# A change to a kernel

A Trainium2 kernel in raw Bass for eight cores. Each change is traced through the code before it is run; then its result is given, and at the end why.

## The inputs

From the reference program:

~~~python
kernel_name = 'mk_recurrent_d1_jaxref_2048_06e6ce'
~~~

The reference program's inputs, by name, type and shape, before any split over the cores:

~~~text
L0_attn_x: float32 [4, 4096, 2048]
L0_attn_Wq: float32 [2048, 2048]
L0_attn_Wk: float32 [2048, 2048]
L0_attn_Wv: float32 [2048, 2048]
L0_attn_Wo: float32 [2048, 2048]
L0_ffn_shared_w1: float32 [2, 2048, 1408]
L0_ffn_shared_b1: float32 [2, 1408]
L0_ffn_shared_w2: float32 [2, 1408, 2048]
L0_ffn_shared_b2: float32 [2, 2048]
L0_ffn_routed_w1: float32 [16, 2048, 1408]
L0_ffn_routed_b1: float32 [16, 1408]
L0_ffn_routed_w2: float32 [16, 1408, 2048]
L0_ffn_routed_b2: float32 [16, 2048]
L0_ffn_centroids: float32 [16, 2048]
L0_ffn_bias: float32 [16]
~~~

## The kernel

This version passes the check below. Parts that the changes do not touch are left out, as marked.

~~~python
import numpy as np
import ml_dtypes
from contextlib import ExitStack
import concourse.bass as bass
import concourse.mybir as mybir
from concourse.bass_utils import run_bass_kernel_spmd
F32 = mybir.dt.float32
BF16 = mybir.dt.bfloat16
I32 = mybir.dt.int32
AF = mybir.ActivationFunctionType
ALU = mybir.AluOpType
AX = mybir.AxisListType
D = 2048
DC = 16
T = 2048
HALO = 512
TK = 2560
NT = 16
NTA = 20
H = 16
DH = 128
FF = 1408
FCN = 11
NE = 18
NR = 16
KR = 4
SCALE = float(128 ** -0.5)
EPS = 1e-5
BT = 128
NBK = (T * KR + NR * (BT - 1)) // BT
# ... lines 31 to 36 stand in the diff
    def __init__(self, nc, ctx):
        self.nc, self.ctx = nc, ctx
        self.h = {}
        self.c = {}
    def sem(self, name):
        if name not in self.h:
            self.h[name] = self.ctx.enter_context(self.nc.semaphore(name))
            self.c[name] = 0
        return self.h[name]
    def inc(self, name, instr, k):
        instr.then_inc(self.sem(name), k)
        self.c[name] += k
    def n(self, name):
        return self.c.get(name, 0)
def bc(ap, dims):
    return bass.AP(ap.tensor, ap.offset, [list(ap.ap[0])] + [list(d) for d in dims])
def build_program():
    nc = bass.Bass("TRN2", target_bir_lowering=False)
    x_own = nc.dram_tensor("x_own", [T, D], F32, kind="ExternalInput").ap()
    x_halo = nc.dram_tensor("x_halo", [HALO, D], F32, kind="ExternalInput").ap()
# ... lines 57 to 65 stand in the diff
    b2h = nc.dram_tensor("b2h", [NE, D], F32, kind="ExternalInput").ap()
    cenh = nc.dram_tensor("cenT", [128, DC * 16], F32, kind="ExternalInput").ap()
    gbh = nc.dram_tensor("gbias", [1, 16], F32, kind="ExternalInput").ap()
    cosh = nc.dram_tensor("cosf", [128, TK], F32, kind="ExternalInput").ap()
    sinh = nc.dram_tensor("sinf", [128, TK], F32, kind="ExternalInput").ap()
    p128h = nc.dram_tensor("p128", [128, 128], F32, kind="ExternalInput").ap()
    idh = nc.dram_tensor("iden", [128, 128], F32, kind="ExternalInput").ap()
    maskh = nc.dram_tensor("masksb", [128, 25 * 128], F32, kind="ExternalInput").ap()
    uph = nc.dram_tensor("upper", [128, 128], F32, kind="ExternalInput").ap()
    rch = nc.dram_tensor("rconst", [128, 16 + NK + NBK + 1], F32, kind="ExternalInput").ap()
    tokh = nc.dram_tensor("tokid", [128, NT], I32, kind="ExternalInput").ap()
    outh = nc.dram_tensor("out", [T, D], F32, kind="ExternalOutput").ap()
    qt_d = nc.dram_tensor("qt_d", [NT * 128, H * 128], BF16, kind="Internal").ap()
    kt_d = nc.dram_tensor("kt_d", [NTA * 128, H * 128], BF16, kind="Internal").ap()
    v_d = nc.dram_tensor("v_d", [TK, D], BF16, kind="Internal").ap()
    s_d = nc.dram_tensor("s_d", [T, D], BF16, kind="Internal").ap()
    xnr_d = nc.dram_tensor("xnr_d", [T, D], BF16, kind="Internal").ap()
# ... lines 83 to 91 stand in the diff
    L = Ledger(nc, gctx)
    PH = L.sem("ph")
    pno = [0]
    idenb = gctx.enter_context(nc.sbuf_tensor("idenb", [128, 128], BF16))
    p128b = gctx.enter_context(nc.sbuf_tensor("p128b", [128, 128], BF16))
    stats = gctx.enter_context(nc.sbuf_tensor("stats", [128, NTA, 2], F32))
    ones2 = gctx.enter_context(nc.sbuf_tensor("ones2", [128, 128], BF16))
    gate = gctx.enter_context(nc.sbuf_tensor("gate", [128, KR, NT], F32))
    slot_i = gctx.enter_context(nc.sbuf_tensor("slot_i", [128, KR, NT], I32))
    epsb = gctx.enter_context(nc.sbuf_tensor("epsb", [128, 1], F32))
    sF = ExitStack()
# ... lines 103 to 108 stand in the diff
    sA = ExitStack()
    xnT = sA.enter_context(nc.sbuf_tensor("xnT", [128, DC, T], BF16))
    sB = ExitStack()
    xnTh = sB.enter_context(nc.sbuf_tensor("xnTh", [128, DC, HALO], BF16))
    cosf = sB.enter_context(nc.sbuf_tensor("cosf_s", [128, TK], F32))
    sinf = sB.enter_context(nc.sbuf_tensor("sinf_s", [128, TK], F32))
    sC = ExitStack()
    iden32 = sC.enter_context(nc.sbuf_tensor("iden32", [128, 128], F32))
    cenT = sC.enter_context(nc.sbuf_tensor("cenT_s", [128, DC, 16], F32))
    ones1 = sC.enter_context(nc.sbuf_tensor("ones1", [1, 128], F32))
    gbias = sC.enter_context(nc.sbuf_tensor("gbias_s", [1, 16], F32))
    bplane = sC.enter_context(nc.sbuf_tensor("bplane", [128, 16], F32))
    upb = sC.enter_context(nc.sbuf_tensor("upb", [128, 128], BF16))
    rcon = sC.enter_context(nc.sbuf_tensor("rcon", [128, 16 + NK + NBK + 1], F32))
    tokid = sC.enter_context(nc.sbuf_tensor("tokid_s", [128, NT], I32))
    sgr = sC.enter_context(nc.sbuf_tensor("sgr", [128, NT, 16], F32))
    block = gctx.enter_context(nc.Block())
    def barrier(names):
        pno[0] += 1
        @block.sync
        def _(sy):
            for s in names:
                sy.wait_ge(L.sem(s), L.n(s))
            sy.sem_inc(PH, 1)
# ... lines 133 to 148 stand in the diff
        p128s = p0.enter_context(nc.sbuf_tensor("p128s", [128, 128], F32))
        ups = p0.enter_context(nc.sbuf_tensor("ups", [128, 128], F32))
        psbp = p0.enter_context(nc.psum_tensor("psbp", [128, 16], F32))
        @block.sync
        def _(sy):
            for dst, src in [(iden32, idh), (gbias, gbh), (b232, b2h), (p128s, p128h),
                             (ups, uph), (rcon, rch), (tokid, tokh)]:
                i = sy.dma_start(out=dst[:], in_=src)
                L.inc("c_dma", i, 16)
            i = sy.dma_start(out=cenT[:], in_=cenh.rearrange("p (dc j) -> p dc j", dc=DC))
            L.inc("c_dma", i, 16)
            for j in range(2):
                i = sy.dma_start(out=b1s[:, j, :], in_=b1t[j * 128:(j + 1) * 128, :])
                L.inc("c_dma", i, 16)
        @block.gpsimd
        def _(g):
            g.wait_ge(L.sem("c_dma"), L.n("c_dma"))
            g.memset(ones1[:], 1.0)
            g.memset(ones2[:], 1.0)
            g.memset(GTb[:], 1.0)
            g.memset(epsb[:], EPS)
            g.tensor_copy(out=idenb[:], in_=iden32[:])
# ... lines 171 to 185 left out
    def xnT_sl(tt, dc, lo=0, hi=128):
        if tt < 4:
            return xnTh[:, dc, tt * 128 + lo:tt * 128 + hi]
        return xnT[:, dc, (tt - 4) * 128 + lo:(tt - 4) * 128 + hi]
    def xnT_grp(dc, g):
        if g == 0:
            return xnTh[:, dc, :]
        return xnT[:, dc, (g - 1) * 512:g * 512]
    with ExitStack() as p1:
        xb = [p1.enter_context(nc.sbuf_tensor(f"xb{i}", [128, D], F32)) for i in range(3)]
        xn32 = [p1.enter_context(nc.sbuf_tensor(f"xn32_{i}", [128, D], F32)) for i in range(3)]
        xnT32 = [p1.enter_context(nc.sbuf_tensor(f"xnT32_{i}", [128, DC, 128], F32))
# ... lines 198 to 204 left out
        def _(sy):
            prol(sy)
            for tt in range(NTA):
                if tt >= 3:
                    sy.wait_ge(L.sem("p1_xn"), tt - 2)
                src = x_halo[tt * 128:(tt + 1) * 128, :] if tt < 4 else \
                    x_own[(tt - 4) * 128:(tt - 3) * 128, :]
                i = sy.dma_start(out=xb[tt % 3][:], in_=src)
                L.inc(f"p1_xd{tt % 3}", i, 16)
        @block.gpsimd
        def _(g):
            prol(g)
            for ot in range(NT):
# ... lines 218 to 224 left out
                precast(g, min(ot, PC_LN), min(ot + 1, PC_LN))
        @block.scalar
        def _(s):
            prol(s)
            def evacuate(tt):
# ... lines 230 to 233 left out
                for b in range(4):
                    s.wait_ge(L.sem("p1_tr"), 4 * tt + b + 1)
                    dst = xnT32[ot % 2][:, 4 * b:4 * b + 4, :] if ot >= 0 else \
                        xnTh[:, 4 * b:4 * b + 4, tt * 128:(tt + 1) * 128]
                    i = s.copy(out=dst, in_=pst[b][:])
# ... lines 239 to 253 left out
        def _(v):
            prol(v)
            def normalise(tt):
# ... lines 257 to 259 left out
                v.drain()
# ... lines 261 to 265 left out
                i = v.tensor_scalar(out=xn32[tt % 3][:], in0=xb[tt % 3][:],
                                    scalar1=stats[:, tt, 0:1], scalar2=stats[:, tt, 1:2],
                                    op0=ALU.subtract, op1=ALU.mult)
                L.inc("p1_xn", i, 1)
            for tt in range(NTA):
# ... lines 271 to 273 left out
                v.drain()
# ... lines 275 to 280 left out
            v.drain()
            normalise(NTA - 1)
        @block.tensor
        def _(t):
            prol(t)
            def emit_scores(ot):
                t.wait_ge(L.sem("p1_ev"), 4 * (ot + 5))
                for dc in range(DC):
                    i = t.matmul(pssc[:, ot, 0:16], xnT32[ot % 2][:, dc, :], cenT[:, dc, :],
                                 start=(dc == 0), stop=(dc == DC - 1))
                L.inc("p1_scm", i, 1)
            for tt in range(NTA):
                t.wait_ge(L.sem("p1_xn"), tt + 1)
                for b in range(4):
                    if tt >= 1:
                        t.wait_ge(L.sem("p1_ev"), 4 * (tt - 1) + b + 1)
                    for q in range(4):
                        dc = 4 * b + q
                        i = t.transpose(out=pst[b][:, q, :],
                                        in_=xn32[tt % 3][:, dc * 128:(dc + 1) * 128],
# ... lines 301 to 308 left out
    wvb = [pv.enter_context(nc.sbuf_tensor(f"wvb{i}", [128, DC, 512], BF16)) for i in range(2)]
    def load_wv(g_, do):
        for q in range(2):
            i = g_.dma_start(out=wvb[do % 2][:, q * 8:(q + 1) * 8, :],
                             in_=bass.AP(wvT.tensor, q * 8 * 128 * D + do * 512,
                                         [[D, 128], [128 * D, 8], [1, 512]]))
            L.inc(f"v_wd{do % 2}", i, 16)
    with ExitStack() as p2:
        wbf = [p2.enter_context(nc.sbuf_tensor(f"wbf{i}", [128, DC, 128], BF16)) for i in range(4)]
# ... lines 318 to 337 left out
        for gi, (ck, g, part) in enumerate(groups):
            lastg[ck] = gi
            firstg.setdefault(ck, gi)
        def grp_meta(gi):
            ck, g, part = groups[gi]
            h = ck if part == 0 else ck - 16
            if part == 0:
                off = HALO + g * 512
                dst = qt_d
                scale = SCALE
                rhs_g = g + 1
            else:
                off = g * 512
                dst = kt_d
                scale = 1.0
                rhs_g = g
            return ck, h, g, off, dst, scale, rhs_g
        def emit_qw(g_, gi):
            ck, h, g, off, dst, scale, rhs_g = grp_meta(gi)
            g_.wait_ge(L.sem("p2_rt"), gi + 1)
            t0 = off if dst is kt_d else g * 512
            dsta = bass.AP(dst.tensor, (t0 // 128) * 128 * (H * 128) + h * 128,
                           [[H * 128, 128], [128 * H * 128, 4], [1, 128]])
            i = g_.dma_start(out=dsta,
# ... lines 362 to 373 left out
        def _(g_):
            prol(g_)
            for ck in range(NCK):
                if ck >= 4:
                    g_.wait_ge(L.sem("p2_mm"), lastg[ck - 4] + 1)
                i = g_.dma_start(out=wbf[ck % 4][:].rearrange("p dc f -> p (dc f)"),
                                 in_=wqk[chunks[ck] * 128:(chunks[ck] + 1) * 128, :])
                L.inc(f"p2_wd{ck % 4}", i, 16)
                n0, n1 = (ck * (PC_QK - PC_LN) // NCK, (ck + 1) * (PC_QK - PC_LN) // NCK)
                precast(g_, PC_LN + n0, PC_LN + n1)
                if ck >= NCK - 2:
                    load_wv(g_, ck - NCK + 2)
        @block.tensor
        def _(t):
            prol(t)
            for gi in range(len(groups)):
                ck, h, g, off, dst, scale, rhs_g = grp_meta(gi)
# ... lines 391 to 395 left out
                for dc in range(DC):
                    i = t.matmul(psq[gi % 2][:], wbf[ck % 4][:, dc, :],
                                 xnT_grp(dc, rhs_g), start=(dc == 0), stop=(dc == 15))
# ... lines 399 to 413 left out
        def _(s):
            prol(s)
            for gi in range(len(groups)):
                ck, h, g, off, dst, scale, rhs_g = grp_meta(gi)
# ... lines 418 to 428 left out
        def rope_finish(v, j):
            _, _, _, off, _, _, _ = grp_meta(j)
            v.wait_ge(L.sem("p2_sh"), j + 1)
            i = v.tensor_tensor(out=t2b[:], in0=pshf[j % 2][:],
                                in1=sinf[:, off:off + 512], op=ALU.mult)
            L.inc("p2_t2", i, 1)
            v.wait_ge(L.sem("p2_ea"), j + 1)
            v.tensor_tensor(out=t1b[0][:], in0=qa32[j % 2][:],
                            in1=cosf[:, off:off + 512], op=ALU.mult)
            v.drain()
            if j >= 2:
                v.wait_ge(L.sem(f"p2_qw{j % 2}"), 16 * ((j - 2) // 2 + 1))
            i = v.tensor_tensor(out=qstg[j % 2][:], in0=t1b[0][:],
                                in1=t2b[:], op=ALU.add)
            L.inc("p2_rt", i, 1)
            v.drain()
# ... lines 445 to 454 left out
    with pv as pr:
        def r3(name, dt=F32):
            return pr.enter_context(nc.sbuf_tensor(name, [128, NT, 16], dt))
# ... lines 458 to 482 left out
        eb = pr.enter_context(nc.sbuf_tensor("eb", [128, NBK], F32))
        chg = pr.enter_context(nc.sbuf_tensor("chg", [128, NBK], F32))
        bidf = pr.enter_context(nc.sbuf_tensor("bidf", [128, NBK], F32))
        widf = pr.enter_context(nc.sbuf_tensor("widf", [128, NBK], F32))
        bidx = pr.enter_context(nc.sbuf_tensor("bidx", [128, NBK], I32))
        zer = pr.enter_context(nc.sbuf_tensor("zer", [128, NSLOT // 128], I32))
# ... lines 489 to 496 left out
        pcol = rcon[:, 16 + NK + NBK:17 + NK + NBK]
        @block.vector
        def _(v):
            prol(v)
            v.tensor_tensor(out=sc[:], in0=sgr[:], in1=bc(bplane[:], [[0, NT], [1, 16]]),
                            op=ALU.add)
            v.drain()
            for r in range(KR):
                src = sc if r == 0 else cur[(r - 1) % 2]
                v.reduce_max(out=mr[:, r, :], in_=src[:], axis=AX.X)
                v.drain()
                v.tensor_tensor(out=eq[:], in0=src[:], in1=bc(mr[:, r, :], [[1, NT], [0, 16]]),
                                op=ALU.is_equal)
                v.drain()
                v.tensor_tensor(out=cand[:], in0=eq[:], in1=rev_b, op=ALU.mult)
                v.drain()
                v.reduce_max(out=mi[:], in_=cand[:], axis=AX.X)
                v.drain()
                v.tensor_tensor(out=oh[r][:], in0=cand[:], in1=bc(mi[:], [[1, NT], [0, 16]]),
                                op=ALU.is_equal)
                v.drain()
                if r < KR - 1:
                    v.scalar_tensor_tensor(out=cur[r % 2][:], in0=oh[r][:], scalar=-3e38,
                                           in1=src[:], op0=ALU.mult, op1=ALU.add)
                    v.drain()
            v.tensor_tensor(out=mk0[:], in0=oh[0][:], in1=oh[1][:], op=ALU.add)
            v.tensor_tensor(out=mk1[:], in0=oh[2][:], in1=oh[3][:], op=ALU.add)
            v.drain()
            i = v.tensor_tensor(out=mkb[:], in0=mk0[:], in1=mk1[:], op=ALU.add)
            L.inc("r_mk", i, 1)
            v.tensor_tensor(out=mkf[:], in0=mk0[:], in1=mk1[:], op=ALU.add)
            v.tensor_tensor(out=ms[0][:], in0=mr[:, 0, :], in1=mr[:, 1, :], op=ALU.add)
            v.drain()
            v.tensor_tensor(out=ms[1][:], in0=ms[0][:], in1=mr[:, 2, :], op=ALU.add)
            v.drain()
            v.tensor_tensor(out=ms[0][:], in0=ms[1][:], in1=mr[:, 3, :], op=ALU.add)
            v.drain()
            v.tensor_single_scalar(out=ms[1][:], in_=ms[0][:], scalar=1e-8, op=ALU.max)
            v.drain()
            v.reciprocal(out=rec[:], in_=ms[1][:])
            v.drain()
            v.tensor_tensor(out=gate[:], in0=mr[:], in1=bc(rec[:], [[0, KR], [1, NT]]),
                            op=ALU.mult)
            v.tensor_tensor(out=tmp3[:], in0=sc[:], in1=mkf[:], op=ALU.mult)
            v.drain()
            i = v.tensor_tensor(out=gm[:], in0=tmp3[:], in1=bc(rec[:], [[1, NT], [0, 16]]),
                                op=ALU.mult)
# ... lines 544 to 547 left out
            v.drain()
            for t_ in range(1, NT):
                v.tensor_tensor(out=off[:, t_, :], in0=off[:, t_ - 1, :],
                                in1=tot_s[:, t_ - 1, :], op=ALU.add)
                v.drain()
            v.tensor_tensor(out=nex[:], in0=off[:, NT - 1, :], in1=tot_s[:, NT - 1, :],
                            op=ALU.add)
            v.drain()
            v.tensor_tensor(out=bcmp[:], in0=bc(nex[:], [[1, 16], [0, NK]]), in1=kio_b,
                            op=ALU.is_gt)
            v.drain()
            v.reduce_sum(out=blk[:], in_=bcmp[:], axis=AX.X)
            v.drain()
            v.tensor_copy(out=cum[0][:], in_=blk[:])
            v.drain()
            for k in range(4):
                st = 1 << k
                a, b = cum[k % 2], cum[(k + 1) % 2]
                v.tensor_tensor(out=b[:, st:], in0=a[:, st:], in1=a[:, :16 - st], op=ALU.add)
                v.tensor_copy(out=b[:, :st], in_=a[:, :st])
                v.drain()
            v.tensor_tensor(out=base[:], in0=cum[0][:], in1=blk[:], op=ALU.subtract)
            v.tensor_tensor(out=slot[:], in0=pspre[:], in1=off[:], op=ALU.add)
            v.tensor_tensor(out=ecmp[:], in0=bc(cum[0][:], [[0, NBK], [1, 16]]), in1=bio_b,
                            op=ALU.is_le)
            v.drain()
            v.scalar_tensor_tensor(out=tmp3[:], in0=bc(base[:], [[0, NT], [1, 16]]),
                                   scalar=float(BT), in1=slot[:], op0=ALU.mult, op1=ALU.add)
            v.reduce_sum(out=eb[:], in_=ecmp[:], axis=AX.X)
            v.drain()
            for r in range(KR):
                v.tensor_tensor(out=oh[r][:], in0=oh[r][:], in1=tmp3[:], op=ALU.mult)
            v.drain()
            for r in range(KR):
                v.reduce_sum(out=slf[:, r, :], in_=oh[r][:], axis=AX.X)
            v.drain()
            i = v.tensor_copy(out=slot_i[:], in_=slf[:])
            L.inc("r_sl", i, 1)
            v.tensor_single_scalar(out=widf[:], in_=eb[:], scalar=float(NR - 1), op=ALU.min)
            v.drain()
            v.memset(chg[:, 0:1], 1.0)
            v.tensor_tensor(out=chg[:, 1:], in0=widf[:, 1:], in1=widf[:, :NBK - 1],
                            op=ALU.not_equal)
            v.tensor_scalar(out=bidf[:], in0=widf[:], scalar1=128.0, scalar2=pcol,
                            op0=ALU.mult, op1=ALU.add)
# ... lines 593 to 598 stand in the diff
            v.tensor_single_scalar(out=widf[:], in_=eb[:], scalar=SKIP, op=ALU.add)
            v.drain()
            i = v.tensor_copy(out=widx[:], in_=widf[:])
            L.inc("r_wi", i, 1)
        def prefix_counts(t):
            t.wait_ge(L.sem("r_mk"), 1)
            i = t.matmul(pspre[:].rearrange("p t e -> p (t e)"), upb[:],
                         mkb[:].rearrange("p t e -> p (t e)"), start=True, stop=True)
            L.inc("r_pre", i, 1)
            i = t.matmul(pstot[:].rearrange("p t e -> p (t e)"), ones2[:],
                         mkb[:].rearrange("p t e -> p (t e)"), start=True, stop=True)
            L.inc("r_pre", i, 1)
        def gates_T(t, q4):
            if q4 == 0:
                t.wait_ge(L.sem("r_gm"), 1)
            for k in range(4):
                i = t.transpose(out=psgt[:, k * 128:(k + 1) * 128],
                                in_=gm[:, q4 * 4 + k, :], identity=iden32[:])
            L.inc("r_gt", i, 1)
        @block.tensor
        def _(t):
            prol(t)
            for gv in range(4 * NTA):
                do, tt = divmod(gv, NTA)
                if tt == 0:
                    t.wait_ge(L.sem(f"v_wd{do % 2}"), 32 * (do // 2 + 1))
# ... lines 625 to 632 left out
                for dc in range(DC):
                    i = t.matmul(psv[gv % 3][:], xnT_sl(tt, dc), wvb[do % 2][:, dc, :],
                                 start=(dc == 0), stop=(dc == DC - 1))
# ... lines 636 to 651 left out
        def _(g):
# ... lines 653 to 660 left out
            for r in range(KR):
                for t_ in range(NT):
                    i = g.indirect_dma_start(
                        out=inv_d,
                        out_offset=bass.IndirectOffsetOnAxis(ap=slot_i[:, r, t_:t_ + 1], axis=0),
                        in_=tokid[:, t_:t_ + 1], in_offset=None)
# ... lines 667 to 669 left out
            precast(g, PC_QK, PC_V)
# ... lines 671 to 673 left out
            for k in range(NBK):
                i = g.indirect_dma_start(
                    out=b1r[:, k, :], out_offset=None, in_=b1rt,
                    in_offset=bass.IndirectOffsetOnAxis(ap=bidx[:, k:k + 1], axis=0))
                L.inc("r_b1", i, 16)
        @block.sync
        def _(sy):
            prol(sy)
            for j in range(NT // 2):
                i = sy.dma_start(
                    out=xnT_d[j * 128:(j + 1) * 128, :].rearrange("p (dc t) -> p dc t", dc=DC),
                    in_=xnT[:, :, j * 256:(j + 1) * 256])
                L.inc("v_xt", i, 16)
            for gv in range(4 * NTA):
                do, tt = divmod(gv, NTA)
                sy.wait_ge(L.sem("v_ev"), gv + 1)
                i = sy.dma_start(out=v_d[tt * 128:(tt + 1) * 128, do * 512:(do + 1) * 512],
# ... lines 691 to 703 left out
    wb1 = [sW.enter_context(nc.sbuf_tensor(f"wb1_{g}", [128, DC, 128 * (hi - lo)], BF16))
           for g, (lo, hi) in enumerate(W1G)]
    with ExitStack() as p4:
# ... lines 707 to 728 left out
        def _(sy):
# ... lines 730 to 742 left out
            def store(e):
                qt, do = divmod(e, 4)
                sy.wait_ge(L.sem("a_sev"), e + 1)
                i = sy.dma_start(out=s_d[qt * 128:(qt + 1) * 128, do * 512:(do + 1) * 512],
                                 in_=sst[e % 3][:])
                L.inc(f"a_st{e % 3}", i, 16)
            load_q(0)
            for kt in range(6):
                load_kv(kt)
            load_q(1)
            for u in range(NU + WLAG + 4):
                qt, i16 = divmod(u, 16)
                if i16 == 4 and 1 <= qt < NT:
                    if qt + 5 < NTA:
                        load_kv(qt + 5)
                    if qt + 1 < NT:
                        load_q(qt + 1)
                w = u - WLAG - 2
                if w >= 0 and w % 4 == 3 and w < NU:
                    store(w // 4)
        @block.gpsimd
        def _(g_):
            prol(g_)
            i = g_.dma_start(out=masks[:].rearrange("p a t -> p (a t)"), in_=maskh)
            L.inc("a_mk", i, 16)
            for h in range(H):
                i = g_.dma_start(out=wo_s[:, h, :], in_=woT[h * 128:(h + 1) * 128, :])
                L.inc("a_wo", i, 16)
# ... lines 771 to 780 stand in the diff
        def ntb_a(n):
            return n - ntb_v(n)
        @block.tensor
        def _(t):
            prol(t)
            def scores(u):
                qt, h = divmod(u, H)
                if h == 0:
                    for kt in range(qt, qt + 5):
                        t.wait_ge(L.sem(f"a_kv{kt % 6}"), 32 * (kt // 6 + 1))
                    t.wait_ge(L.sem(f"a_q{qt % 2}"), 16 * (qt // 2 + 1))
                if u >= 2:
                    t.wait_ge(L.sem("a_ex"), u - 1)
                for d in range(5):
                    t.matmul(pss[u % 2][:, d * 128:(d + 1) * 128],
                             qts[qt % 2][:, h * 128:(h + 1) * 128],
                             kts[(qt + d) % 6][:, h * 128:(h + 1) * 128],
                             start=(d == 0 or d == 4), stop=False)
                dlist = range(5) if qt < 4 else (0, 4)
                tc = min(qt, 4)
                for d in dlist:
                    last_b0 = (d == max(x for x in dlist if x < 4))
# ... lines 803 to 827 left out
            def project(w):
                qt, i16 = divmod(w, 16)
                do, q4 = divmod(i16, 4)
# ... lines 831 to 836 left out
                for h2 in range(4 * q4, 4 * q4 + 4):
                    i = t.matmul(psw[:], aoT[qt % 2][:, h2, :], wo_s[:, h2, do * 512:(do + 1) * 512],
# ... lines 839 to 851 left out
        def _(v):
            prol(v)
            for u in range(NU + WLAG):
                if u < NU:
                    v.wait_ge(L.sem("a_smm"), u + 1)
                    i = v.reduce_max(out=negm[u % 2][:], in_=pss[u % 2][:, 0:640],
                                     axis=AX.X, negate=True)
# ... lines 859 to 867 left out
                if 0 <= j < NU:
                    v.wait_ge(L.sem("a_ex"), j + 1)
                    v.reciprocal(out=rcx[j % 2][:], in_=smx[j % 2][:])
                    v.drain()
                    if j >= 2:
                        v.wait_ge(L.sem("a_tmm"), j - 1)
                    i = v.tensor_single_scalar(out=pan[j % 2][:], in_=pa[j % 2][:],
                                               scalar=rcx[j % 2][:, 0:1], op=ALU.mult)
# ... lines 876 to 909 left out
                    L.inc("a_ex", i, 1)
        barrier(["a_st0", "a_st1", "a_st2", "a_sev", "a_aoe", "a_avm", "a_wmm"])
    NS5 = 2 * NT // 2
    NALL = NBK + NS5
    with ExitStack() as p5:
        def buf(name, shape, dt):
            return p5.enter_context(nc.sbuf_tensor(name, shape, dt))
        wb2 = [buf(f"wb2_{do}", [128, FCN, 512], BF16) for do in range(4)]
        hT = buf("hT", [128, FCN, 256], BF16)
        xgT = buf("xgT", [128, DC, 128], BF16)
        xt5 = buf("xt5", [128, DC, 256], BF16)
        row2 = [buf(f"row2_{i}", [128, D], BF16) for i in range(2)]
        row4 = [buf(f"row4_{i}", [128, D], F32) for i in range(2)]
        acc = [buf(f"acc{i}", [128, D], F32) for i in range(4)]
        yg = [buf(f"yg{i}", [128, D], F32) for i in range(3)]
        nmr = buf("nmr", [128, NT], F32)
        xg, s5 = row2[0], row2
        ystg, x5 = row4, row4
        psh = [p5.enter_context(nc.psum_tensor(f"psh{i}", [128, 512], F32)) for i in range(3)]
        psy = [p5.enter_context(nc.psum_tensor(f"psy{i}", [128, 512], F32)) for i in range(3)]
        psx = [p5.enter_context(nc.psum_tensor(f"psx{i}", [128, 8, 128], BF16)) for i in range(2)]
        def nymm(n):
            return 4 * min(n, NBK) + 8 * max(n - NBK, 0)
        def wload(n):
            return n + 1 if n < NBK else NBK + 1 + (n - NBK) // (NS5 // 2)
        def yg_of(p, i, r):
            return 3 * i + r if p == 0 else 3 * NT + i
# ... lines 937 to 944 stand in the diff
                i = g_.indirect_dma_start(
                    out=xg[:], out_offset=None, in_=xnr_d,
                    in_offset=bass.IndirectOffsetOnAxis(ap=inv_s[:, k:k + 1], axis=0))
                L.inc("p5_xg", i, 16)
            def load_w1(n, g):
                if n >= 1:
                    g_.wait_ge(L.sem("p5_hmm"), FCN * (n - 1) + W1G[g][1])
                dst = wb1[g][:].rearrange("p dc f -> p (dc f)")
                if n < NBK:
# ... lines 954 to 964 stand in the diff
                    g_.wait_ge(L.sem("p5_ymm"), nymm(n - 1) + per * (do + 1))
                dst = wb2[do][:].rearrange("p fc d -> p (fc d)")
                if n < NBK:
# ... lines 968 to 978 stand in the diff
                    g_.wait_ge(L.sem("f_yu"), z - 2)
                i = g_.indirect_dma_start(
                    out=yg[z % 3][:], out_offset=None, in_=y_d,
                    in_offset=bass.IndirectOffsetOnAxis(ap=slot_i[:, r, i_:i_ + 1], axis=0))
                L.inc(f"f_yg{z % 3}", i, 16)
            load_x(0)
            for n in range(NALL):
                m = n - NBK
                if m < 0 or m % (NS5 // 2) == 0:
# ... lines 988 to 997 stand in the diff
                if m >= 0:
                    p, j = divmod(m, NS5 // 2)
                    for i_ in (2 * j, 2 * j + 1):
                        for r in ((0, 1, 2) if p == 0 else (3,)):
                            gather(p, i_, r)
        @block.tensor
        def _(t):
            prol(t)
            def gather_T(k):
                t.wait_ge(L.sem("p5_xg"), 16 * (k + 1))
                for q in range(2):
                    u = 2 * k + q
                    if u >= 2:
                        t.wait_ge(L.sem("p5_te"), u - 1)
                    for d8 in range(8):
                        dc = q * 8 + d8
                        i = t.transpose(out=psx[q][:, d8, :], in_=xg[:, dc * 128:(dc + 1) * 128],
                                        identity=idenb[:])
                    L.inc("p5_tr", i, 1)
            gather_T(0)
            for n in range(NALL):
                m = n - NBK
                width = 128 if m < 0 else 256
                for g, (lo, hi) in enumerate(W1G):
                    t.wait_ge(L.sem(f"p5_w1d{g}"), 16 * wload(n))
                    for fc in range(lo, hi):
                        gh = n * FCN + fc
                        if gh >= 3:
                            t.wait_ge(L.sem("p5_hev"), gh - 2)
                        if fc == 0:
# ... lines 1028 to 1031 left out
                        for dc in range(DC):
                            i = t.matmul(psh[gh % 3][:, :width],
                                         wb1[g][:, dc, (fc - lo) * 128:(fc - lo + 1) * 128],
                                         xgT[:, dc, :] if m < 0 else xt5[:, dc, :],
                                         start=(dc == 0), stop=(dc == DC - 1))
# ... lines 1037 to 1039 left out
                t.wait_ge(L.sem("p5_hev"), FCN * (n + 1))
                for do in range(4):
                    t.wait_ge(L.sem(f"p5_w2d{do}"), 16 * wload(n))
                    for hf in range(width // 128):
                        gy = nymm(n) + do * (width // 128) + hf
                        if gy >= 3:
                            t.wait_ge(L.sem("p5_yev"), gy - 2)
                        bias2 = 0 <= m < NS5 // 2
                        for fc in range(FCN):
                            i = t.matmul(psy[gy % 3][:], hT[:, fc, hf * 128:(hf + 1) * 128],
                                         wb2[do][:, fc, :], start=(fc == 0),
                                         stop=(fc == FCN - 1 and not bias2))
                        if bias2:
                            tok0 = m * 256 + hf * 128
                            i = t.matmul(psy[gy % 3][:], GTb[:, tok0:tok0 + 128],
                                         b2b[:, do * 512:(do + 1) * 512],
# ... lines 1056 to 1058 left out
        def _(s):
            prol(s)
            def silu(i_):
                s.wait_ge(L.sem("p5_yev"), nymm(NBK + NS5 // 2 + i_ // 2 + 1))
# ... lines 1063 to 1065 left out
            for n in range(NALL):
                m = n - NBK
                width = 128 if m < 0 else 256
                for fc in range(FCN):
                    if fc == 2 and m > NS5 // 2:
                        for i_ in (2 * (m - 1 - NS5 // 2), 2 * (m - 1 - NS5 // 2) + 1):
                            silu(i_)
                    gh = n * FCN + fc
                    s.wait_ge(L.sem("p5_hmm"), gh + 1)
                    bias = b1r[:, n, fc:fc + 1] if m < 0 else \
                        b1s[:, m // (NS5 // 2), fc:fc + 1]
                    i = s.activation(out=hT[:, fc, :width], in_=psh[gh % 3][:, :width],
# ... lines 1078 to 1082 left out
        def _(v):
            prol(v)
            v.scalar_tensor_tensor(out=nmr[:], in0=stats[:, 4:, 0], scalar=-1.0,
                                   in1=stats[:, 4:, 1], op0=ALU.mult, op1=ALU.mult)
# ... lines 1087 to 1092 left out
            for n in range(NBK):
                if n + 1 < NBK:
                    copy_xT(n + 1)
                for do in range(4):
                    gy = 4 * n + do
                    v.wait_ge(L.sem("p5_ymm"), gy + 1)
                    if n >= 2 and do == 0:
                        v.wait_ge(L.sem(f"p5_yst{n % 2}"), 16 * (n // 2))
                    i = v.tensor_copy(out=ystg[n % 2][:, do * 512:(do + 1) * 512],
                                      in_=psy[gy % 3][:])
                    L.inc("p5_yev", i, 1)
            def add_routed(p, i_, r):
# ... lines 1105 to 1107 left out
                if r == 0:
                    i = v.tensor_single_scalar(out=a[:], in_=yg[z % 3][:],
                                               scalar=gate[:, r, i_:i_ + 1], op=ALU.mult)
                else:
                    i = v.scalar_tensor_tensor(out=a[:], in0=yg[z % 3][:],
                                               scalar=gate[:, r, i_:i_ + 1], in1=a[:],
                                               op0=ALU.mult, op1=ALU.add)
                L.inc("f_yu", i, 1)
                v.drain()
            def finish(i_):
# ... lines 1118 to 1120 left out
                v.tensor_tensor(out=a[:], in0=a[:], in1=s5[i_ % 2][:], op=ALU.mult)
                v.drain()
                v.wait_ge(L.sem(f"f_x{i_ % 2}"), 16 * (NT // 2 + i_ // 2 + 1))
                i = v.tensor_tensor(out=a[:], in0=a[:], in1=x5[i_ % 2][:], op=ALU.add)
                L.inc("f_fin", i, 1)
            for m in range(NS5):
                p, j = divmod(m, NS5 // 2)
                for i_ in (2 * j, 2 * j + 1):
                    if p == 0:
# ... lines 1130 to 1134 left out
                        i = v.scalar_tensor_tensor(out=acc[i_ % 4][:], in0=x5[i_ % 2][:],
                                                   scalar=stats[:, i_ + 4, 1:2],
                                                   in1=acc[i_ % 4][:],
                                                   op0=ALU.mult, op1=ALU.add)
# ... lines 1139 to 1145 left out
                v.drain()
                for do in range(4):
                    for hf in range(2):
                        gy = nymm(NBK + m) + 2 * do + hf
                        v.wait_ge(L.sem("p5_ymm"), gy + 1)
                        a = acc[(2 * j + hf) % 4][:, do * 512:(do + 1) * 512]
                        i = v.tensor_tensor(out=a, in0=psy[gy % 3][:], in1=a, op=ALU.add)
# ... lines 1153 to 1156 left out
        def _(sy):
            prol(sy)
            def load_xt(m):
                j = m % (NS5 // 2)
                if m >= 1:
                    sy.wait_ge(L.sem("p5_hmm"), FCN * (NBK + m))
                i = sy.dma_start(out=xt5[:].rearrange("p dc t -> p (dc t)"),
# ... lines 1164 to 1205 left out
            for m in range(NS5):
                p, j = divmod(m, NS5 // 2)
                if m + 1 < NS5:
                    load_xt(m + 1)
                if p == 0:
                    if j + 1 < NS5 // 2:
# ... lines 1212 to 1218 left out
                else:
# ... lines 1220 to 1224 left out
                    if j + 1 < NS5 // 2:
# ... lines 1226 to 1232 left out
    sF.close()
    gctx.close()
    return nc
def _host_constants(hf):
# ... lines 1237 to 1262 left out
    masksb = masks.reshape(128, 25 * 128)
    return cosf, sinf, masksb
def _expert_tables(w1, w2, b1):
    a1 = w1.reshape(NE, DC, 128, FF).transpose(0, 2, 1, 3)
    w1t = [np.ascontiguousarray(a1[:, :, :, lo * 128:hi * 128]).reshape(WROWS, -1)
           for lo, hi in W1G]
    a2 = w2.reshape(NE, FCN, 128, D).transpose(0, 2, 1, 3)
    w2t = [np.ascontiguousarray(a2[:, :, :, do * 512:(do + 1) * 512]).reshape(WROWS, -1)
           for do in range(4)]
    b1t = np.ascontiguousarray(b1.reshape(NE, FCN, 128).transpose(0, 2, 1)).reshape(WROWS, FCN)
    return w1t, w2t, b1t
def _route_constants():
    p = np.arange(128)
    upper = (p[:, None] < p[None, :]).astype(np.float32)
    rconst = np.zeros((128, 16 + NK + NBK + 1), np.float32)
    rconst[:, 0:16] = 16 - np.arange(16)
    rconst[:, 16:16 + NK] = BT * np.arange(NK)
    rconst[:, 16 + NK:16 + NK + NBK] = np.arange(NBK)
    rconst[:, 16 + NK + NBK] = p
    tokid = (p[:, None] + 128 * np.arange(NT)[None, :]).astype(np.int32)
    return upper, rconst, tokid
def prep_inputs(L0_attn_x, L0_attn_Wq, L0_attn_Wk, L0_attn_Wv, L0_attn_Wo,
                L0_ffn_shared_w1, L0_ffn_shared_b1, L0_ffn_shared_w2, L0_ffn_shared_b2,
                L0_ffn_routed_w1, L0_ffn_routed_b1, L0_ffn_routed_w2, L0_ffn_routed_b2,
                L0_ffn_centroids, L0_ffn_bias):
    x = np.ascontiguousarray(np.asarray(L0_attn_x, dtype=np.float32))
    wqk = np.concatenate([np.asarray(L0_attn_Wq, np.float32), np.asarray(L0_attn_Wk, np.float32)])
    wqk = np.ascontiguousarray(wqk.reshape(2 * H, 128, DC, 128).transpose(0, 3, 2, 1)
                               .reshape(2 * H * 128, DC * 128))
    wvT = np.ascontiguousarray(np.asarray(L0_attn_Wv, np.float32).T)
    woT = np.ascontiguousarray(np.asarray(L0_attn_Wo, np.float32).T)
    w1 = np.concatenate([np.asarray(L0_ffn_shared_w1, np.float32),
                         np.asarray(L0_ffn_routed_w1, np.float32)], 0)
    w2 = np.concatenate([np.asarray(L0_ffn_shared_w2, np.float32),
                         np.asarray(L0_ffn_routed_w2, np.float32)], 0)
# ... lines 1298 to 1303 stand in the diff
    cenT = np.ascontiguousarray(cen.T.reshape(DC, 128, 16).transpose(1, 0, 2)
                                .reshape(128, DC * 16))
    gbias = np.ascontiguousarray(np.asarray(L0_ffn_bias, np.float32).reshape(1, 16))
    p128 = np.zeros((128, 128), np.float32)
    for i in range(64):
        p128[2 * i, 2 * i + 1] = 1.0
        p128[2 * i + 1, 2 * i] = 1.0
    iden = np.eye(128, dtype=np.float32)
    upper, rconst, tokid = _route_constants()
    consts = {hf: _host_constants(hf) for hf in range(2)}
    in_maps = []
    for c in range(8):
        b, hf = divmod(c, 2)
        P0 = hf * 2048
        cosf, sinf, masksb = consts[hf]
        x_own = np.ascontiguousarray(x[b, P0:P0 + T])
        x_halo = np.ascontiguousarray(x[b, P0 - HALO:P0]) if hf == 1 else \
            np.zeros((HALO, D), np.float32)
        m = dict(x_own=x_own, x_halo=x_halo, wqk=wqk, wvT=wvT, woT=woT,
# ... lines 1323 to 1330 stand in the diff
    in_maps = prep_inputs(**inputs)
    nc = build_program()
    res = run_bass_kernel_spmd(nc, in_maps, core_ids=list(range(8)))
    out = np.empty((4, 4096, D), np.float32)
    for c in range(8):
        b, hf = divmod(c, 2)
        out[b, hf * 2048:(hf + 1) * 2048] = res.results[c]["out"]
    return out
~~~

## The check

Each version is built for the chip and then run in the instruction-level simulator with its race detector on. The run must end, and the outputs must be finite and agree with the reference within bounds. A version can fail by a data race, a semaphore race, a deadlock, NaN or inf, wrong values, a read of memory that it has not written, or a refusal by the build. The simulator fills memory that was never written with NaN and refuses most reads of bytes that still belong to an earlier tile. The race detector takes semaphore waits and drains, with what follows from them, as order. Queue order serves between TensorE's matmuls and transposes, except in the row-tile case below; on another engine it does not order a compute instruction's write after an earlier compute instruction's read, whatever the distance. It also counts as data races, when nothing orders them, two engines on one PSUM bank and 32-partition quadrant, reads included; two matmuls from different row tiles of one tiling mode into one bank and quadrant; and two Pool instructions in which different Q7 cores both read or both write the same 16 partitions, the cores being counted from each operand's start partition. A wait on an engine's compute instruction covers its earlier compute instructions. Most reads of SBUF or PSUM bytes last written under another tensor's name are refused, padding included.

## Change 1, to the kernel above

~~~diff
--- before.py
+++ after.py
@@ -31,6 +31,7 @@
 NSLOT = NBK * BT
 NK = T // BT
 SKIP = 65536.0
+KP = 9
 WROWS = NE * 128
 W1G = [(0, 3), (3, 6), (6, 9), (9, 11)]
 class Ledger:
@@ -57,9 +58,13 @@
     wqk = nc.dram_tensor("wqk", [2 * H * 128, DC * 128], F32, kind="ExternalInput").ap()
     wvT = nc.dram_tensor("wvT", [D, D], F32, kind="ExternalInput").ap()
     woT = nc.dram_tensor("woT", [D, D], F32, kind="ExternalInput").ap()
-    w1t = [nc.dram_tensor(f"w1t{g}", [WROWS, DC * 128 * (hi - lo)], F32, kind="ExternalInput").ap()
+    w1t = [nc.dram_tensor(f"w1t{g}", [256, DC * 128 * (hi - lo)], F32, kind="ExternalInput").ap()
            for g, (lo, hi) in enumerate(W1G)]
-    w2t = [nc.dram_tensor(f"w2t{do}", [WROWS, FCN * 512], F32, kind="ExternalInput").ap()
+    w2t = [nc.dram_tensor(f"w2t{do}", [256, FCN * 512], F32, kind="ExternalInput").ap()
+           for do in range(4)]
+    w1r = [nc.dram_tensor(f"w1r{g}", [NR * 128, DC * 128 * (hi - lo)], F32,
+                          kind="ExternalInput").ap() for g, (lo, hi) in enumerate(W1G)]
+    w2r = [nc.dram_tensor(f"w2r{do}", [NR * 128, FCN * 512], F32, kind="ExternalInput").ap()
            for do in range(4)]
     b1t = nc.dram_tensor("b1t", [2 * 128, FCN], F32, kind="ExternalInput").ap()
     b1rt = nc.dram_tensor("b1rt", [NR * 128, FCN], F32, kind="ExternalInput").ap()
@@ -83,9 +88,9 @@
     inv_d = nc.dram_tensor("inv_d", [NSLOT, 1], I32, kind="Internal").ap()
     acc_d = nc.dram_tensor("acc_d", [T, D], F32, kind="Internal").ap()
     xnT_d = nc.dram_tensor("xnT_d", [NT // 2 * 128, DC * 256], BF16, kind="Internal").ap()
-    w1c = [nc.dram_tensor(f"w1c{g}", [NR * 128, DC * 128 * (hi - lo)], BF16, kind="Internal").ap()
+    w1c = [nc.dram_tensor(f"w1c{g}", [KP * 128, DC * 128 * (hi - lo)], BF16, kind="Internal").ap()
            for g, (lo, hi) in enumerate(W1G)]
-    w2c = [nc.dram_tensor(f"w2c{do}", [NR * 128, FCN * 512], BF16, kind="Internal").ap()
+    w2c = [nc.dram_tensor(f"w2c{do}", [KP * 128, FCN * 512], BF16, kind="Internal").ap()
            for do in range(4)]
     y_d = nc.dram_tensor("y_d", [NSLOT, D], F32, kind="Internal").ap()
     gctx = ExitStack()
@@ -103,6 +108,7 @@
     b1s = sF.enter_context(nc.sbuf_tensor("b1s", [128, 2, FCN], F32))
     b1r = sF.enter_context(nc.sbuf_tensor("b1r", [128, NBK, FCN], F32))
     widx = sF.enter_context(nc.sbuf_tensor("widx", [128, NBK], I32))
+    widr = sF.enter_context(nc.sbuf_tensor("widr", [128, NBK], I32))
     inv_s = sF.enter_context(nc.sbuf_tensor("inv_s", [128, NSLOT // 128], I32))
     GTb = sF.enter_context(nc.sbuf_tensor("GTb", [NE, T], BF16))
     b2b = sF.enter_context(nc.sbuf_tensor("b2b", [NE, D], BF16))
@@ -133,16 +139,16 @@
         L.c["ph"] += 1
     def prol(eng):
         eng.wait_ge(PH, pno[0])
-    NPC = NR * 8
-    PC_LN, PC_QK, PC_V = 12, 52, 60
+    NPC = KP * 8
+    PC_LN, PC_QK, PC_V = (7, 36, 40)
     def precast(g_, lo, hi):
         for pc in range(lo, min(hi, NPC)):
             if pc >= 4:
                 g_.wait_ge(L.sem(f"pc{pc % 4}"), 16 * (pc // 4))
             e, c = divmod(pc, 8)
-            src, dst = (w1t[c], w1c[c]) if c < 4 else (w2t[c - 4], w2c[c - 4])
+            src, dst = (w1r[c], w1c[c]) if c < 4 else (w2r[c - 4], w2c[c - 4])
             i = g_.dma_start(out=dst[e * 128:(e + 1) * 128, :],
-                             in_=src[(2 + e) * 128:(3 + e) * 128, :])
+                             in_=src[(NR - 1 - e) * 128:(NR - e) * 128, :])
             L.inc(f"pc{pc % 4}", i, 16)
     with ExitStack() as p0:
         b232 = p0.enter_context(nc.sbuf_tensor("b232", [NE, D], F32))
@@ -593,6 +599,17 @@
             v.drain()
             i = v.tensor_copy(out=bidx[:], in_=bidf[:])
             L.inc("r_bi", i, 1)
+            v.tensor_scalar(out=widf[:], in0=widf[:], scalar1=float(NR - 1), scalar2=-128.0,
+                            op0=ALU.subtract, op1=ALU.mult)
+            v.drain()
+            v.tensor_scalar(out=widf[:], in0=widf[:], scalar1=pcol, scalar2=SKIP,
+                            op0=ALU.add, op1=ALU.add)
+            v.drain()
+            v.scalar_tensor_tensor(out=eb[:], in0=chg[:], scalar=-SKIP, in1=widf[:],
+                                   op0=ALU.mult, op1=ALU.add)
+            v.drain()
+            v.tensor_copy(out=widr[:], in_=eb[:])
+            v.drain()
             v.scalar_tensor_tensor(out=eb[:], in0=chg[:], scalar=-SKIP, in1=bidf[:],
                                    op0=ALU.mult, op1=ALU.add)
             v.drain()
@@ -771,10 +788,22 @@
             precast(g_, PC_V, NPC)
             for q in range(4):
                 g_.wait_ge(L.sem(f"pc{q}"), L.n(f"pc{q}"))
+            row_c = g_.alloc_register("row_c4")
+            g_.reg_mov(row_c, KP * 128 - 1)
+            row_r = g_.alloc_register("row_r4")
+            g_.reg_mov(row_r, (NR - KP) * 128 - 1)
             for g in range(4):
                 i = g_.indirect_dma_start(
                     out=wb1[g][:].rearrange("p dc f -> p (dc f)"), out_offset=None, in_=w1c[g],
-                    in_offset=bass.IndirectOffsetOnAxis(ap=widx[:, 0:1], axis=0))
+                    in_offset=bass.IndirectOffsetOnAxis(ap=widx[:, 0:1], axis=0),
+                    bounds_check=row_c, oob_is_err=False)
+                L.inc(f"p5_w1b{g}", i, 16)
+            for g in range(4):
+                g_.wait_ge(L.sem(f"p5_w1b{g}"), 16)
+                i = g_.indirect_dma_start(
+                    out=wb1[g][:].rearrange("p dc f -> p (dc f)"), out_offset=None, in_=w1r[g],
+                    in_offset=bass.IndirectOffsetOnAxis(ap=widr[:, 0:1], axis=0),
+                    bounds_check=row_r, oob_is_err=False)
                 L.inc(f"p5_w1d{g}", i, 16)
         def ntb_v(n):
             return (n + 2) // 3
@@ -937,8 +966,10 @@
         @block.gpsimd
         def _(g_):
             prol(g_)
-            last_row = g_.alloc_register("last_row")
-            g_.reg_mov(last_row, NR * 128 - 1)
+            row_c = g_.alloc_register("row_c")
+            g_.reg_mov(row_c, KP * 128 - 1)
+            row_r = g_.alloc_register("row_r")
+            g_.reg_mov(row_r, (NR - KP) * 128 - 1)
             def load_x(k):
                 if k >= 1:
                     g_.wait_ge(L.sem("p5_tr"), 2 * k)
@@ -954,11 +985,21 @@
                     i = g_.indirect_dma_start(
                         out=dst, out_offset=None, in_=w1c[g],
                         in_offset=bass.IndirectOffsetOnAxis(ap=widx[:, n:n + 1], axis=0),
-                        bounds_check=last_row, oob_is_err=False)
+                        bounds_check=row_c, oob_is_err=False)
+                    L.inc(f"p5_w1b{g}", i, 16)
                 else:
                     e = (n - NBK) // (NS5 // 2)
                     i = g_.dma_start(out=dst, in_=w1t[g][e * 128:(e + 1) * 128, :])
-                L.inc(f"p5_w1d{g}", i, 16)
+                    L.inc(f"p5_w1d{g}", i, 16)
+            def load_w1r(n, g):
+                if n < NBK:
+                    g_.wait_ge(L.sem(f"p5_w1b{g}"), 16 * (n + 1))
+                    i = g_.indirect_dma_start(
+                        out=wb1[g][:].rearrange("p dc f -> p (dc f)"), out_offset=None,
+                        in_=w1r[g],
+                        in_offset=bass.IndirectOffsetOnAxis(ap=widr[:, n:n + 1], axis=0),
+                        bounds_check=row_r, oob_is_err=False)
+                    L.inc(f"p5_w1d{g}", i, 16)
             def load_w2(n, do):
                 if n >= 1:
                     per = 1 if n <= NBK else 2
@@ -968,11 +1009,21 @@
                     i = g_.indirect_dma_start(
                         out=dst, out_offset=None, in_=w2c[do],
                         in_offset=bass.IndirectOffsetOnAxis(ap=widx[:, n:n + 1], axis=0),
-                        bounds_check=last_row, oob_is_err=False)
+                        bounds_check=row_c, oob_is_err=False)
+                    L.inc(f"p5_w2b{do}", i, 16)
                 else:
                     e = (n - NBK) // (NS5 // 2)
                     i = g_.dma_start(out=dst, in_=w2t[do][e * 128:(e + 1) * 128, :])
-                L.inc(f"p5_w2d{do}", i, 16)
+                    L.inc(f"p5_w2d{do}", i, 16)
+            def load_w2r(n, do):
+                if n < NBK:
+                    g_.wait_ge(L.sem(f"p5_w2b{do}"), 16 * (n + 1))
+                    i = g_.indirect_dma_start(
+                        out=wb2[do][:].rearrange("p fc d -> p (fc d)"), out_offset=None,
+                        in_=w2r[do],
+                        in_offset=bass.IndirectOffsetOnAxis(ap=widr[:, n:n + 1], axis=0),
+                        bounds_check=row_r, oob_is_err=False)
+                    L.inc(f"p5_w2d{do}", i, 16)
             def gather(p, i_, r):
                 z = yg_of(p, i_, r)
                 if z >= 3:
@@ -988,10 +1039,16 @@
                     if n >= 1:
                         for g in range(4):
                             load_w1(n, g)
+                            if g >= 1:
+                                load_w1r(n, g - 1)
+                        load_w1r(n, 3)
                     if n + 1 < NBK:
                         load_x(n + 1)
                     for do in range(4):
                         load_w2(n, do)
+                        if do >= 1:
+                            load_w2r(n, do - 1)
+                    load_w2r(n, 3)
                 if m == 0:
                     for q in range(2):
                         g_.wait_ge(L.sem(f"p5_yst{q}"), 16 * len(range(q, NBK, 2)))
@@ -1298,6 +1355,8 @@
     b1 = np.concatenate([np.asarray(L0_ffn_shared_b1, np.float32),
                          np.asarray(L0_ffn_routed_b1, np.float32)], 0)
     w1t, w2t, b1t = _expert_tables(w1, w2, b1)
+    w1r, w2r = [[np.ascontiguousarray(w[256:].reshape(NR, 128, -1)[::-1]).reshape(NR * 128, -1)
+                 for w in ws] for ws in (w1t, w2t)]
     b2h = np.ascontiguousarray(np.concatenate([np.asarray(L0_ffn_routed_b2, np.float32),
                                                np.asarray(L0_ffn_shared_b2, np.float32)], 0))
     cen = np.asarray(L0_ffn_centroids, np.float32)
@@ -1323,8 +1382,8 @@
                  b1t=b1t[:256], b1rt=b1t[256:], b2h=b2h, cenT=cenT, gbias=gbias, cosf=cosf, sinf=sinf,
                  p128=p128, iden=iden, masksb=masksb, upper=upper, rconst=rconst, tokid=tokid)
         for g in range(4):
-            m[f"w1t{g}"] = w1t[g]
-            m[f"w2t{g}"] = w2t[g]
+            m[f"w1t{g}"], m[f"w1r{g}"] = w1t[g][:256], w1r[g]
+            m[f"w2t{g}"], m[f"w2r{g}"] = w2t[g][:256], w2r[g]
         in_maps.append(m)
     return in_maps
 def kernel(**inputs):
~~~

### Trace

1. Hunks in order.
 - `KP = 9` is added.
 - `w1t`/`w2t` shrink to 256 rows; new inputs `w1r`/`w2r` are F32 with NR*128 = 2048 rows.
 - `w1c`/`w2c` shrink to 9*128 = 1152 rows.
 - New SBUF tensor `widr` [128, NBK] I32.
 - `NPC` = 72, precast split (7, 36, 40), precast source `w1r`/`w2r` with a reversed row block.
 - Vector routing code computes `widr` through `widf` and `eb`.
 - Attention-phase Pool code: two registers, bounds on the first gather, semaphores `p5_w1b{g}`, and a second gather from `w1r`.
 - FFN-phase Pool code: registers `row_c`/`row_r`, `load_w1r`, `load_w2r`, semaphores `p5_w1b`/`p5_w2b`, and a new issue order.
 - Host: reversed tables and input maps.

2. Host tables against precast. `w[256:].reshape(NR, 128, -1)[::-1]` makes block j of `w1r` routed expert 15-j. Precast of e reads `src[(NR - 1 - e) * 128:(NR - e) * 128, :]`, block 15-e, which is expert e. For e=0 that is rows 1920..2047, for e=8 rows 896..1023. Both fit 2048, and the destination ends at row 1151 of 1152. Shared rows: `w1t[g][e * 128:(e + 1) * 128, :]` with e in {0, 1} ends at row 256. All shapes agree.

3. Is every cached piece cast exactly once? The LN phase does 0..6, since `min(ot, PC_LN)` saturates at 7. The QK phase does 7..35 by consecutive integer cuts of 29 over NCK. The V phase does 36..39, and attention does 40..71. Each `pc{q}` gets 18 increments, 288 in all. A piece waits `16 * (pc // 4)` before issue, so one copy per semaphore is in flight. Before the first gather, `g_.wait_ge(L.sem(f"pc{q}"), L.n(f"pc{q}"))` waits for 288, so all 1152 rows of every `w1c` and `w2c` have landed.

4. Index arithmetic. NBK = (8192+2032)//128 = 79. `widf` holds w = min(eb, 15). The first new op gives (w-15)*(-128) = (15-w)*128; the second adds p and 65536; the third subtracts 65536*chg. For w=0, changed: 1920+p, above 895, skipped. For w=8: 896+p, also skipped. For w=9: 768+p, at most 895, taken. For w=15: p, taken. `widx` is 128w+p when changed: w=8 ends at 1151, taken; w=9 starts at 1152, skipped. Thus exactly one gather serves each changed expert, with all 128 partitions on the same side of the bound. Unchanged blocks exceed 65535 in both. Block 15-w of `w1r` holds expert w, so the content is right. All values stay below 2^24, within the Trainium skill's exact range for VectorE's fp32 arithmetic.

5. Do the reused scratch tiles race on VectorE? The skill warns that a same-engine read after write is not safe without order. `chg` and `bidf` read `widf`; the drain before the `bidx` copy follows them, so overwriting `widf` afterwards is ordered. The in-place ops cover the same elements exactly and a drain follows each. `eb` was last read by the `min` into `widf`, drained since. `tensor_copy(out=widr[:], in_=eb[:])` is followed by a drain before `eb` is rewritten. `widf` is next overwritten by the old `eb + SKIP` line, with drains after its last read. `bidf` is only read. No pair is left open.

6. Operand legality: `scalar1=pcol, scalar2=SKIP` mixes one [P, 1] pointer with one immediate, and everything starts at partition 0. The F32-to-BF16 gather is issued from `g_`; the skill ties casting during DMA to SWDGE, and indirect DMA is also Pool's. The longest source row is 16*384*4 = 24576 bytes. The largest index times that is about 67583*24576 = 1.66e9, under 2^31.

7. `widr` visibility: `widr` is written before `widx`, whose copy increments `r_wi`. The barrier list of that phase is left out; a wait on that increment would cover the earlier `widr` copy. The phase prologue already separates the `widx` consumers. No later write to `widr` appears.

8. Semaphore values. At n=0, attention raises `p5_w1b{g}` to 16, waits 16, then raises `p5_w1d{g}` to 16. For n=1, `load_w1` raises `w1b` to 32 and `load_w1r` waits `16 * (n + 1)` = 32, then `w1d` becomes 32; TensorE waits 16*wload(1) = 32. At n=40 all are 656. At n=78: 1264. At n=79, `load_w1` uses the else branch and raises `w1d` to 1280 = 16*wload(79); `load_w1r` does nothing. For `w2`, n=0 occurs in the FFN loop: `w2b` 16, then `w2d` 16. Can two increments be in flight on one semaphore, where the skill warns of early passage? The next `w1b` is issued after the previous one's wait on the same queue. The next `w1d` follows `load_w1`'s `p5_hmm` wait, whose matmuls had waited for the previous `w1d`. The `p5_ymm` wait does the same for `w2d`. None overlap.

9. Write order on `wb1`/`wb2`. Both gathers target the same bytes, and the skill says one queue does not order two DMAs. `g_.wait_ge(L.sem(f"p5_w1b{g}"), 16 * (n + 1))` stands between them, and the `w2b` twin does likewise. Readers of block n-1 are finished through `p5_hmm`/`p5_ymm` before the first gather, hence before the second. The first read of each buffer is safe: `chg[:, 0:1]` is 1, so block 0 loads from one side in full.

10. Could the new order deadlock? At n: w1(0), w1(1), r(0), w1(2), r(1), w1(3), r(2), r(3), load_x(n+1), then the same weave for w2. The inserted waits need only copies already issued by Pool. The engine-dependent waits keep their former sequence. A fully skipped gather must still signal; unchanged blocks in the old version relied on exactly that with `oob_is_err=False`. No cycle forms.

11. Space: `widr` is 79*4 = 316 bytes per partition; the total cannot be formed from the printed lines. Semaphores grow by eight against the 256 on the core, of which some are reserved. Register names differ between the phases.

12. Forecast: the riskiest access is the second gather into `wb1`/`wb2` over the first; the `p5_w1b`/`p5_w2b` wait closes it, and the complementary bounds 1151 and 895 keep the values right. What remains is the builder's treatment of a casting indirect DMA and 316 bytes of space. A pass is expected.

Verdict before the run: it passes the check (chance of passing: 87 in 100).

### Result

The version passed the check. It also gave the right result on a Trainium2 chip.

## Why change 1 passed

A near version failed with a data race:

~~~text
RaceCondition: Single-core race (core 0)
WRITE(wb1_0) without proper synchronization with prior op WRITE(wb1_0) that updates p5_w1d0 to 16, but this WRITE only waited on p5_w1d0 >= 0. Both are SDMA packets (numbered per (queue, engine) ring, over the whole run, in the order their producers registered them): prior is packets on SWDGE queue 0 (qPoolDynamic) engines 0,1,2,3,4,5,6,7,8,9,10,11,12,13,14,15 (#289 on engine 0); current is packets on SWDGE queue 0 (qPoolDynamic) engines 0,1,2,3,4,5,6,7,8,9,10,11,12,13,14,15 (#290 on engine 0): same ring (engine 0), but no packet from #289 up to (not including) #290 carries DMB or WB, and a bi [cut]
[cut]
~~~

From that version to this one:

~~~diff
--- before.py
+++ after.py
@@ -794,12 +794,13 @@
             g_.reg_mov(row_r, (NR - KP) * 128 - 1)
             for g in range(4):
-                dst = wb1[g][:].rearrange("p dc f -> p (dc f)")
                 i = g_.indirect_dma_start(
-                    out=dst, out_offset=None, in_=w1c[g],
+                    out=wb1[g][:].rearrange("p dc f -> p (dc f)"), out_offset=None, in_=w1c[g],
                     in_offset=bass.IndirectOffsetOnAxis(ap=widx[:, 0:1], axis=0),
                     bounds_check=row_c, oob_is_err=False)
-                L.inc(f"p5_w1d{g}", i, 16)
+                L.inc(f"p5_w1b{g}", i, 16)
+            for g in range(4):
+                g_.wait_ge(L.sem(f"p5_w1b{g}"), 16)
                 i = g_.indirect_dma_start(
-                    out=dst, out_offset=None, in_=w1r[g],
+                    out=wb1[g][:].rearrange("p dc f -> p (dc f)"), out_offset=None, in_=w1r[g],
                     in_offset=bass.IndirectOffsetOnAxis(ap=widr[:, 0:1], axis=0),
                     bounds_check=row_r, oob_is_err=False)
@@ -960,5 +961,5 @@
             return 4 * min(n, NBK) + 8 * max(n - NBK, 0)
         def wload(n):
-            return 2 * (n + 1) if n < NBK else 2 * NBK + 1 + (n - NBK) // (NS5 // 2)
+            return n + 1 if n < NBK else NBK + 1 + (n - NBK) // (NS5 // 2)
         def yg_of(p, i, r):
             return 3 * i + r if p == 0 else 3 * NT + i
@@ -986,13 +987,18 @@
                         in_offset=bass.IndirectOffsetOnAxis(ap=widx[:, n:n + 1], axis=0),
                         bounds_check=row_c, oob_is_err=False)
-                    L.inc(f"p5_w1d{g}", i, 16)
-                    i = g_.indirect_dma_start(
-                        out=dst, out_offset=None, in_=w1r[g],
-                        in_offset=bass.IndirectOffsetOnAxis(ap=widr[:, n:n + 1], axis=0),
-                        bounds_check=row_r, oob_is_err=False)
+                    L.inc(f"p5_w1b{g}", i, 16)
                 else:
                     e = (n - NBK) // (NS5 // 2)
                     i = g_.dma_start(out=dst, in_=w1t[g][e * 128:(e + 1) * 128, :])
-                L.inc(f"p5_w1d{g}", i, 16)
+                    L.inc(f"p5_w1d{g}", i, 16)
+            def load_w1r(n, g):
+                if n < NBK:
+                    g_.wait_ge(L.sem(f"p5_w1b{g}"), 16 * (n + 1))
+                    i = g_.indirect_dma_start(
+                        out=wb1[g][:].rearrange("p dc f -> p (dc f)"), out_offset=None,
+                        in_=w1r[g],
+                        in_offset=bass.IndirectOffsetOnAxis(ap=widr[:, n:n + 1], axis=0),
+                        bounds_check=row_r, oob_is_err=False)
+                    L.inc(f"p5_w1d{g}", i, 16)
             def load_w2(n, do):
                 if n >= 1:
@@ -1005,13 +1011,18 @@
                         in_offset=bass.IndirectOffsetOnAxis(ap=widx[:, n:n + 1], axis=0),
                         bounds_check=row_c, oob_is_err=False)
-                    L.inc(f"p5_w2d{do}", i, 16)
-                    i = g_.indirect_dma_start(
-                        out=dst, out_offset=None, in_=w2r[do],
-                        in_offset=bass.IndirectOffsetOnAxis(ap=widr[:, n:n + 1], axis=0),
-                        bounds_check=row_r, oob_is_err=False)
+                    L.inc(f"p5_w2b{do}", i, 16)
                 else:
                     e = (n - NBK) // (NS5 // 2)
                     i = g_.dma_start(out=dst, in_=w2t[do][e * 128:(e + 1) * 128, :])
-                L.inc(f"p5_w2d{do}", i, 16)
+                    L.inc(f"p5_w2d{do}", i, 16)
+            def load_w2r(n, do):
+                if n < NBK:
+                    g_.wait_ge(L.sem(f"p5_w2b{do}"), 16 * (n + 1))
+                    i = g_.indirect_dma_start(
+                        out=wb2[do][:].rearrange("p fc d -> p (fc d)"), out_offset=None,
+                        in_=w2r[do],
+                        in_offset=bass.IndirectOffsetOnAxis(ap=widr[:, n:n + 1], axis=0),
+                        bounds_check=row_r, oob_is_err=False)
+                    L.inc(f"p5_w2d{do}", i, 16)
             def gather(p, i_, r):
                 z = yg_of(p, i_, r)
@@ -1029,8 +1040,14 @@
                         for g in range(4):
                             load_w1(n, g)
+                            if g >= 1:
+                                load_w1r(n, g - 1)
+                        load_w1r(n, 3)
                     if n + 1 < NBK:
                         load_x(n + 1)
                     for do in range(4):
                         load_w2(n, do)
+                        if do >= 1:
+                            load_w2r(n, do - 1)
+                    load_w2r(n, 3)
                 if m == 0:
                     for q in range(2):
~~~

The delicate place is the second gather into a weight tile. Each routed block now issues two gathers into `wb1[g]`, first from `w1c[g]` by `widx`, then from `w1r[g]` by `widr`, both from Pool's queue. The Trainium skill's DMA page gives the rule: one queue or engine does not order two DMAs, only the completion semaphore does. The first gather counts on `p5_w1b{g}`, and `g_.wait_ge(L.sem(f"p5_w1b{g}"), 16)` holds Pool before the second. Later blocks wait `16 * (n + 1)`, and the `p5_w2b` twins do the same for `wb2`. TensorE waits on `p5_w1d{g}`, which for a routed block only the second gather raises, so it is held behind both.

The near version issued the second gather directly after the first, both counting on `p5_w1d{g}`. Its message names exactly that pair: two writes of `wb1_0`, the prior taking `p5_w1d0` to 16, the current having waited only for `>= 0`, packets #289 and #290 on one ring of `qPoolDynamic`.

The values hold because the indices are complementary: a changed expert w of at most 8 stays within bound 1151 through `widx`, and w of at least 9 within 895 through `widr`. At least one gather of each pair therefore writes no row, so the near version's harm on a chip is doubtful; not run.

The trace in hindsight. The forecast was right. Step 9 decided it, with step 8's counts: `p5_w1b` 16, 32, 656 and 1264 recount correctly, and 1280 is both the count on `p5_w1d` after the load of n=79 and `16 * wload(79)`; the second shared expert's load at n=87 brings it to 1296, which is `16 * wload(87)`. Step 7 rests on the left-out barrier list, and step 11's total cannot be formed. The result settles the doubts of step 12 for this version: the build accepted the casting indirect gather and the extra 316 bytes. It also settles step 10's point that a fully skipped gather still signals, since the run ended and the chip's result was right.

To carry over. When a change splits one load into two DMAs that target the same bytes, check that the issuing engine waits for the first one's completion semaphore before it issues the second, even on one queue and even if bounds make one of them write nothing.
